# A change to a kernel

A Trainium2 kernel in raw Bass. Each change is traced through the code before it is run; then its result is given, and at the end why.

## The inputs

From the reference program:

~~~python
kernel_name = 'mk_macaron_d1_jaxref_r8_0dc3fc'
~~~

The reference program's inputs, by name, type and shape:

~~~text
L0_attn_hidden_states: float32 [16, 256, 128]
L0_attn_Wq: float32 [128, 128]
L0_attn_Wk: float32 [128, 128]
L0_attn_Wv: float32 [128, 128]
L0_attn_Wo: float32 [128, 128]
L0_ffn_gate_w: float32 [8, 128]
L0_ffn_expert_bias: float32 [8]
L0_ffn_w1: float32 [8, 128, 352]
L0_ffn_w2: float32 [8, 352, 128]
L0_ffn_w3: float32 [8, 128, 352]
~~~

## The kernel

This version passes the check below. Parts that the changes do not touch are left out, as marked.

~~~python
from contextlib import ExitStack
import concourse.bass as bass
import numpy as np
from concourse import mybir
P = 128
BATCH, SEQ, D = 16, 256, 128
HEADS, HD = 16, 8
PAIRS = HEADS // 2
EXPERTS, HIDDEN, TOP_K = 8, 352, 2
TILES = BATCH * SEQ // P
HALVES = 2
TH = TILES // HALVES
NB = BATCH // HALVES
NT = TOP_K * TH + EXPERTS - 1
NP = TOP_K * TH // 2
NS = EXPERTS - 1
NL = NP + NS
HC = -(-HIDDEN // P)
HT = HIDDEN - (HC - 1) * P
WROW = 2 * HIDDEN + HC * D
WRING = 4
# ... lines 22 to 31 stand in the diff
ROWS = 64
F32, BF16, I32 = mybir.dt.float32, mybir.dt.bfloat16, mybir.dt.int32
ALU, ACT, AX = mybir.AluOpType, mybir.ActivationFunctionType, mybir.AxisListType
C_ID, C_BEFORE, C_ONES = 0, P, 2 * P
# ... lines 36 to 39 left out
C_PART = C_SEG + EXPERTS * TH
C_TOK = C_PART + 1
C_IOTA = C_TOK + KT
C_END = C_IOTA + P
def constants():
    c = np.zeros((P, C_END), np.float32)
    c[:, C_ID:C_ID + P] = np.eye(P)
    c[:, C_BEFORE:C_BEFORE + P] = np.triu(np.ones((P, P)), 1)
    c[:, C_ONES:C_ONES + P] = 1
    c[:, C_REV:C_STEP] = EXPERTS - np.arange(EXPERTS)
    c[:, C_STEP:C_TILE] = P * np.arange(TH)
    c[:, C_TILE:C_TILE + NP] = np.arange(NP)
# ... lines 52 to 58 stand in the diff
    if value > 0:
        eng.wait_ge(sem, value)
def aside(sides, i):
    for side, ticks, settle in sides:
        advance(side, ticks, i)
        if i == settle:
            for _ in side:
                pass
def advance(side, ticks, i):
    for _ in range(ticks(i)):
        next(side, None)
def build(nc, x, xt, wq, wk, wv, wo, gate, bias, experts, consts, out):
    with ExitStack() as ctx:
        def sb(name, shape, dt=F32):
            return ctx.enter_context(nc.sbuf_tensor(name, shape, dt))
        def sem(name):
            return ctx.enter_context(nc.semaphore(name))
        X = sb("X", [P, TILES, D])
        CT = sb("CT", [P, C_END])
        WR = sb("WR", [P, WRING, WROW])
# ... lines 79 to 82 left out
        stats6 = sb("stats6", [P, TH, 6])
        mean, var, rstd, rough = ([sb(f"{n}{h}", [P, TH]) for h in range(HALVES)]
                                  for n in ("mean", "var", "rstd", "rough"))
        shift = [sb(f"shift{h}", [P, TH]) for h in range(HALVES)]
        amean, arstd = sb("amean", [P, TILES]), sb("arstd", [P, TILES])
        msum, mdiff, msq, rr = (sb(n, [P, TH]) for n in ("msum", "mdiff", "msq", "rr"))
        half_power = sb("half_power", [P, TH])
        xn = sb("xn", [P, TH, D])
# ... lines 91 to 100 left out
        coef = sb("coef", [P, TOP_K, TH])
# ... lines 102 to 108 left out
        passed = sb("passed", [P, NL, EXPERTS])
        slot_f = sb("slot_f", [P, TOP_K, TH])
        slot = [sb(f"slot{h}", [P, TOP_K, TH], I32) for h in range(HALVES)]
        expert_f = sb("expert_f", [P, NL])
        expert = [sb(f"expert{h}", [P, NL], I32) for h in range(HALVES)]
# ... lines 114 to 133 stand in the diff
        xa, xaT = sb("xa", [P, 2, D]), sb("xaT", [P, SEQ])
        split = sb("split", [P, 2, 3, SEQ], BF16)
        resid = sb("resid", [P, 2, SEQ])
        QS = [sb(f"QS{q}", [P, PAIRS, SEQ], BF16) for q in range(3)]
        KS = [sb(f"KS{q}", [P, PAIRS, SEQ], BF16) for q in range(3)]
# ... lines 139 to 148 left out
        PS = [banks[:, b, :] for b in range(8)]
        s_x = [sem(f"s_x{h}") for h in range(HALVES)]
        s_const = sem("s_const")
        s_wl = [sem(f"s_wl{r}") for r in range(WRING)]
        s_half = sem("s_half")
# ... lines 154 to 168 stand in the diff
        s_st = [sem(f"s_st{r}") for r in range(RING)]
        GC = 4
        s_gath = [[sem(f"s_gath{h}_{c}") for c in range(GC)] for h in range(HALVES)]
        s_comb = sem("s_comb")
        s_out = sem("s_out")
        s_xa, s_at, s_ate, s_qk, s_v, s_ve = (sem(n) for n in ("s_xa", "s_at", "s_ate", "s_qk", "s_v", "s_ve"))
        s_hi, s_res, s_mid, s_lo = (sem(n) for n in ("s_hi", "s_res", "s_mid", "s_lo"))
        s_wr = [sem(f"s_wr{q}") for q in range(2)]
        s_stack = [[sem(f"s_stack{q}_{c}") for c in range(2)] for q in range(3)]
        s_mrow = [sem(f"s_mrow{q}") for q in range(3)]
        s_s, s_max, s_nm, s_nmt, s_nmte = (sem(n) for n in ("s_s", "s_max", "s_nm", "s_nmt", "s_nmte"))
        s_sc, s_exp2, s_av, s_ove = (sem(n) for n in ("s_sc", "s_exp2", "s_av", "s_ove"))
        s_ot, s_on, s_ont, s_onte, s_proj, s_add = (sem(n) for n in ("s_ot", "s_on", "s_ont", "s_onte",
                                                                     "s_proj", "s_add"))
        s_wa, s_vzero = sem("s_wa"), sem("s_vzero")
        chain = [0]
        def link(eng, ins):
            chain[0] += 1
            ins.then_inc(s_dve, 1)
            eng.wait_ge(s_dve, chain[0])
        block = ctx.enter_context(nc.Block())
        def norm_stats(eng, h, tiles, mean):
            for t in range(0, TH, 4):
                for i in range(t, t + 4):
# ... lines 193 to 237 stand in the diff
            eng.wait_ge(s_lge, (1, 2, 2 + NB, 2 + BATCH)[g])
            over_e = lambda a: a.unsqueeze(2).to_broadcast([P, TH, EXPERTS])
            over_t = lambda a: a.unsqueeze(1).to_broadcast([P, TH, EXPERTS])
            rev = over_t(CT[:, C_REV:C_STEP])
            link(eng, eng.tensor_tensor(shifted[:], over_e(mean[h][:, :]), over_t(gsum), ALU.mult))
            half = raw[:, EXPERTS * (1 + h * TH):EXPERTS * (1 + (h + 1) * TH)].rearrange("p (t e) -> p t e", e=EXPERTS)
            link(eng, eng.tensor_tensor(shifted[:], half, shifted[:], ALU.subtract))
            yield
            link(eng, eng.tensor_tensor(logits[:], shifted[:], over_e(rstd[h][:, :]), ALU.mult))
# ... lines 247 to 253 stand in the diff
            link(eng, eng.reciprocal(total[:], total[:]))
            yield
            link(eng, eng.tensor_tensor(score[:], weight[:], over_e(total[:, :]), ALU.mult))
            link(eng, eng.tensor_tensor(biased[:], score[:], over_t(BIAS[:, :]), ALU.add))
# ... lines 258 to 270 left out
            link(eng, eng.tensor_tensor(taken[:].rearrange("p e t -> p t e"), chosen[:, 0], chosen[:, 1],
                                        ALU.add))
            eng.tensor_reduce(rowsum[:], taken[:], AX.X, ALU.add).then_inc(s_rowsum, 1)
            yield
            for k in range(TOP_K):
# ... lines 276 to 295 stand in the diff
            et = [P, EXPERTS, TH]
            link(eng, eng.tensor_tensor(over[:], counts.unsqueeze(2).to_broadcast(et),
                                        CT[:, C_STEP:C_TILE].unsqueeze(1).to_broadcast(et), ALU.is_gt))
            link(eng, eng.tensor_reduce(tiles_of[:], over[:], AX.X, ALU.add))
# ... lines 300 to 318 left out
            eng.scalar_tensor_tensor(limit[:], pairs_of[:], 2.0 * P, before, ALU.mult, ALU.subtract)\
               .then_inc(s_lgread, 1)
            eng.wait_ge(s_lgread, 2 * g + 1)
# ... lines 322 to 336 left out
            flat_slot = slot[h][:].rearrange("p k t -> p (k t)")
            eng.tensor_scalar(tile_of[:], flat_slot, 7, None, ALU.arith_shift_right).then_inc(s_slot, 1)
            eng.tensor_scalar(pos[:], flat_slot, P - 1, None, ALU.bitwise_and).then_inc(s_slot, 1)
            eng.wait_ge(s_slot, 2 * (g + 1))
# ... lines 341 to 362 stand in the diff
                link(eng, eng.tensor_tensor(passed[:, first:last, :],
                                            CT[:, C_TILE + first:C_TILE + last].unsqueeze(2).to_broadcast(ne),
                                            end[:, :].unsqueeze(1).to_broadcast(ne), ALU.is_ge))
            yield
# ... lines 367 to 383 stand in the diff
            flat = rows[:].rearrange("p k t d -> p (k t d)")
            if h == 0:
                eng.matmul(where[:, 0:EXPERTS], ones, GATE[:], start=True, stop=True)
            for i in range(TH):
                c = EXPERTS * (i + 1 - h)
                last = eng.matmul(where[:, c:c + EXPERTS], flat[:, (h * TH + i) * P:(h * TH + i + 1) * P], GATE[:],
# ... lines 390 to 396 stand in the diff
            wait(eng, s_lgread, 2 * g)
# ... lines 398 to 459 stand in the diff
                eng.wait_ge(s_lg, 2)
                for r in range(RING):
                    eng.wait_ge(s_st[r], stored((g + 1) * NL - 1 - (((g + 1) * NL - 1 - r) % RING)))
            if n % (KT // GC) == 0:
                wait(eng, s_comb, GC * (g - 1) + n * GC // KT + 1)
            eng.indirect_dma_start(rows[:, k, t, :], None, slots_out[h],
                                   bass.IndirectOffsetOnAxis(ap=slot[h][:, k, t:t + 1], axis=0))\
               .then_inc(s_gath[h][t * GC // TH], 16)
        def combine_part(eng, g, h, c):
            per = TH // GC
            eng.wait_ge(s_gath[h][c], 16 * TOP_K * per * (g // HALVES + 1))
            a, b = (rows[:, k, c * per:(c + 1) * per, :] for k in range(TOP_K))
            xc = X[:, h * TH + c * per:h * TH + (c + 1) * per, :]
            link(eng, eng.tensor_tensor(a, a, b, ALU.add))
            eng.scalar_tensor_tensor(xc, a, 0.5, xc, ALU.mult, ALU.add).then_inc(s_comb, 1)
# ... lines 475 to 478 left out
        def expert_sync(eng, first, last):
            lag = 2
            def weights(i):
                g, l, w, row = load_of(i)
# ... lines 483 to 485 left out
                wait(eng, s_y, i - WRING + 1)
                eng.dma_start(WR[:, i % WRING, :], experts[bass.ds(e, 1), :, :].squeeze(0))\
                   .then_inc(s_wl[i % WRING], 16)
            def rows_out(i):
                g, l, w, row = load_of(i)
# ... lines 491 to 494 left out
            for i in range(first, last + lag + 2):
                if i < last:
                    weights(i)
                if i - lag - 2 >= first:
                    rows_out(i - lag - 2)
# ... lines 500 to 506 stand in the diff
                done.then_inc(s_xt, 1)
            def up(i):
                g, l, w, row = load_of(i)
                n, x, r = w * P, xeT[:, i % 2, 0:w * P], i % WRING
                eng.wait_ge(s_wl[r], 16 * (i // WRING + 1))
                eng.wait_ge(s_xte, i + 1)
                wait(eng, s_act, i - 1)
                for c in range(HC - 1):
                    done = eng.matmul(PS[2 + 2 * (i % 2)][:, c * n:(c + 1) * n], WR[:, r, c * P:(c + 1) * P], x,
                                      start=True, stop=True)
                done.then_inc(s_u1, 1)
                wait(eng, s_hidtail, i)
                for k in range(2):
                    done = eng.matmul(PS[6][0:HT, k * n:(k + 1) * n],
                                      WR[:, r, (k + 1) * HIDDEN - HT:(k + 1) * HIDDEN], x, start=True, stop=True)
                done.then_inc(s_tail, 1)
                wait(eng, s_hid, i - 1)
                for c in range(HC - 1):
                    done = eng.matmul(PS[3 + 2 * (i % 2)][:, c * n:(c + 1) * n],
                                      WR[:, r, HIDDEN + c * P:HIDDEN + (c + 1) * P], x, start=True, stop=True)
                done.then_inc(s_u3, 1)
            def down(i):
                g, l, w, row = load_of(i)
                eng.wait_ge(s_hidtail, i + 1)
                eng.wait_ge(s_hid, i + 1)
                wait(eng, s_ye, i)
                for a in range(w):
                    for c in range(HC):
                        k = P if c < HC - 1 else HT
                        done = eng.matmul(PS[1][:, a * D:(a + 1) * D],
# ... lines 537 to 539 left out
                done.then_inc(s_y, 1)
# ... lines 541 to 549 left out
        def expert_scalar(eng, first, last, *sides):
            def turned(i):
                g, l, w, row = load_of(i)
                eng.wait_ge(s_xt, i + 1)
                wait(eng, s_u3, i - 1)
                eng.copy(xeT[:, i % 2, 0:w * P], PS[0][:, 0:w * P]).then_inc(s_xte, 1)
            turned(first)
            for i in range(first, last + 1):
                if i < last:
                    g, l, w, row = load_of(i)
                    n = w * P
                    eng.wait_ge(s_u1, i + 1)
                    wait(eng, s_hid, i - 1)
# ... lines 563 to 567 left out
                if i > first:
                    g, l, w, row = load_of(i - 1)
                    r = (i - 1) % RING
                    eng.wait_ge(s_y, i)
                    wait(eng, s_st[r], stored(i - 1 - RING))
# ... lines 573 to 589 stand in the diff
                wait(eng, s_y, i - 1)
                eng.tensor_tensor(hidT[0:HT, i % 2, 2 * n:3 * n], PS[6][0:HT, n:2 * n], act1[0:HT, i % 2, 2 * n:3 * n],
                                  ALU.mult).then_inc(s_hidtail, 1)
                eng.wait_ge(s_u3, i + 1)
                eng.wait_ge(s_act, i + 1)
                eng.tensor_tensor(hidT[:, i % 2, 0:2 * n], PS[3 + 2 * (i % 2)][:, 0:2 * n], act1[:, i % 2, 0:2 * n],
                                  ALU.mult).then_inc(s_hid, 1)
                aside(sides, i)
        scale = float(HD) ** -0.5
# ... lines 599 to 601 left out
        def attention_tensor(eng, side, ticks):
            for n in range(-3, BATCH + 1):
                ahead, nxt, now, done = (0 <= n + 3 < BATCH, 0 <= n + 1 < BATCH, 0 <= n < BATCH, 0 <= n - 1 < BATCH)
                for u in range(PAIRS):
# ... lines 606 to 619 left out
                    if ahead and u == 0:
                        m = n + 3
                        eng.wait_ge(s_xa, 2 * (m + 1))
                        wait(eng, s_ve, m)
                        wait(eng, s_nmte, n + 1)
# ... lines 625 to 727 left out
        def attention_scalar(eng, side, ticks):
            for n in range(-3, BATCH + 1):
                ahead, nxt, now, done = (0 <= n + 3 < BATCH, 0 <= n + 1 < BATCH, 0 <= n < BATCH, 0 <= n - 1 < BATCH)
                for u in range(PAIRS):
                    if now:
                        wait(eng, s_av, PAIRS // 2 * n + u // 2 - 1)
                        for k in range(2):
                            f = 2 * (PAIRS * n + u) + k
                            eng.wait_ge(s_sc, f + 1)
                            eng.activation(PT[:, u % 4, 1 - k].rearrange("p t n -> p (t n)"), PS[f % 3], ACT.Exp,
                                           scale=scale).then_inc(s_exp2, 1)
# ... lines 739 to 753 left out
                    if u == 2 and ahead:
# ... lines 755 to 758 left out
                        wait(eng, s_av, PAIRS // 2 * n)
# ... lines 760 to 763 left out
                    if u == 3 and nxt:
# ... lines 765 to 767 left out
                        eng.copy(nmT[:], PS[6][0:4 * PAIRS, :].bitcast(BF16)[:, 0:SEQ]).then_inc(s_nmte, 1)
                    if u == 6 and done:
                        eng.wait_ge(s_ont, n)
                        wait(eng, s_proj, n - 1)
# ... lines 772 to 777 left out
        def raw_read(eng, m):
            eng.wait_ge(s_lg, m + 3)
            c = EXPERTS * (1 + 2 * m)
            eng.copy(raw[:, c:c + 2 * EXPERTS], PS[6][:, SEQ:SEQ + 2 * EXPERTS]).then_inc(s_lge, 1)
        def read_values(eng, n, i):
            eng.wait_ge(s_av, PAIRS // 2 * n + 2 * (i + 1))
            wait(eng, s_ot, 2 * n)
            eng.copy(oT[:, 2 * i:2 * i + 2, :].rearrange("p c n -> p (c n)"), PS[5][:, :]).then_inc(s_ove, 1)
        def normed_pair(eng, n):
            wait(eng, s_at, n)
            for i in range(2):
# ... lines 789 to 795 stand in the diff
                for u in range(PAIRS):
                    if u == 2 and ahead:
                        eng.wait_ge(s_hi, n + 4)
                        eng.tensor_tensor(resid[:], PS[6][:, :].rearrange("p (s n) -> p s n", s=2),
                                          split[:, :, 0, :], ALU.subtract).then_inc(s_res, 1)
                    todo = maxima_of(n, u)
                    if todo is not None:
                        m, pair = todo
                        for e in range(2):
                            f = 2 * (PAIRS * m + pair) + e
                            eng.wait_ge(s_s, f + 1)
                            if pair == 0 and e == 0:
                                wait(eng, s_nm, m)
                            eng.tensor_reduce(mx[:, :, e, pair], PS[3 + e][:, :].rearrange("p (q n) -> p q n", q=2),
                                              AX.X, ALU.max).then_inc(s_max, 1)
                    if u == 2 and ahead:
                        eng.wait_ge(s_mid, n + 4)
                        eng.tensor_tensor(split[:, :, 2, :], resid[:], split[:, :, 1, :], ALU.subtract).then_inc(s_lo, 1)
                    if u == 2 and nxt:
                        eng.wait_ge(s_max, 2 * PAIRS * (n + 2))
                        wait(eng, s_nmt, n + 1)
# ... lines 817 to 819 left out
                        eng.scalar_tensor_tensor(n4[:, :, 1, :], m4, -1.0, n4[:, :, 0, :], ALU.mult,
                                                 ALU.subtract).then_inc(s_nm, 1)
                    if u in (4, 5) and done:
                        qt = u - 4
                        eng.wait_ge(s_ot, 2 * n - 1 + qt)
                        sums = PS[6][:, :].rearrange("p (a c) -> p a c", c=32)
                        link(eng, eng.reciprocal(rsum[:, qt, :], sums[:, :, HD]))
                        wait(eng, s_ont, n - 1)
                        eng.tensor_tensor(on[:, qt, :].rearrange("p (a d) -> p a d", d=HD), sums[:, :, 0:HD],
                                          rsum[:, qt, :].unsqueeze(2).to_broadcast([P, HEADS, HD]),
                                          ALU.mult).then_inc(s_on, 1)
                    if u == 6 and 0 <= n + 4 < BATCH:
                        normed_pair(eng, n + 4)
                    if u == 7 and done:
                        eng.wait_ge(s_proj, n)
# ... lines 835 to 841 stand in the diff
                    stack(eng, n + 2, 0)
                    stack(eng, n + 2, 1)
                if 0 <= n + 1 < BATCH:
                    m = n + 1
                    eng.wait_ge(s_nmte, m + 1)
                    for t in range(2):
                        eng.dma_start(QS[m % 3][STACK + t:STACK + t + ROWS + 1:ROWS],
                                      nmT[2 * PAIRS * t:2 * PAIRS * (t + 1), :]).then_inc(s_mrow[m % 3], 16)
                if n + 3 < BATCH:
# ... lines 851 to 856 left out
                    for s, reps in ((0, 2), (1, 3)):
                        parts = 6 // reps
                        eng.dma_start(flat[s, :, 0:6, :].rearrange("c (a b) n -> c a (b n)", a=reps),
                                      split[:, s, 0:parts, :].rearrange("c b n -> c (b n)").unsqueeze(1)
                                      .to_broadcast([P, reps, parts * SEQ])).then_inc(s_wr[w], 16)
                    eng.dma_start(flat[0, :, 6, :], split[:, 0, 0, :]).then_inc(s_wr[w], 16)
                    eng.dma_start(flat[1, :, 6, :], split[:, 1, 2, :]).then_inc(s_wr[w], 16)
        def stack(eng, m, c):
            q, w = m % 3, m % 2
            eng.wait_ge(s_wr[w], 64 * (m // 2 + 1))
            wait(eng, s_sc, 2 * (PAIRS * (m - 3) + 4 * (c + 1)))
            pairs = slice(4 * c, 4 * c + 4)
            for e in range(2):
                for side, dst in ((0, QS[q]), (1, KS[q])):
# ... lines 871 to 876 stand in the diff
            sp.dma_start(X[:, 0:TH, :], xv[:, 0:TH, :]).then_inc(s_x[0], 16)
            sp.dma_start(CT[:], consts).then_inc(s_const, 16)
            turned_x = rows[:].rearrange("p k t d -> p (k t d)")
# ... lines 880 to 882 left out
            sp.dma_start(BIAS[:], bias.partition_broadcast(P)).then_inc(s_const, 16)
            sp.dma_start(X[:, TH:TILES, :], xv[:, TH:TILES, :]).then_inc(s_x[1], 16)
# ... lines 885 to 891 left out
            for h in range(HALVES):
                for c in range(GC):
                    tiles = slice(h * TH + c * TH // GC, h * TH + (c + 1) * TH // GC)
                    sp.wait_ge(s_comb, GC * (HALVES + h) + c + 1)
                    sp.dma_start(ov[:, tiles, :], X[:, tiles, :]).then_inc(s_out, 16)
            sp.wait_ge(s_out, 16 * HALVES * GC)
        @block.gpsimd
        def _(pool):
            pool.memset(half_power[:], -0.5).then_inc(s_half, 1)
# ... lines 901 to 906 left out
            for q in range(4):
                pool.memset(V1[q][:, :, :, HD:32], 0.0).then_inc(s_vzero, 1)
            pool.wait_ge(s_vzero, 10)
# ... lines 910 to 954 stand in the diff
            act.copy(raw[:, 0:EXPERTS * (TH + 1)], PS[7][:, 0:EXPERTS * (TH + 1)]).then_inc(s_lge, 1)
            act.wait_ge(s_lg, 2)
            act.copy(raw[:, EXPERTS * (TH + 1):], PS[0][:, 0:EXPERTS * TH]).then_inc(s_lge, 1)
# ... lines 958 to 964 stand in the diff
            for _ in side:
                pass
            expert_scalar(act, HALVES * NL, 2 * HALVES * NL, (route_scalar(act, 3), early(2), 3 * NL - 2))
        @block.tensor
        def _(pe):
# ... lines 970 to 972 left out
            for _ in route_tensor(pe, 0):
                pass
            pe.wait_ge(s_lge, 2)
            expert_tensor(pe, 0, HALVES * NL, (route_tensor(pe, 1), early(0), NL - 2))
# ... lines 977 to 983 stand in the diff
            for _ in side:
                pass
            pe.wait_ge(s_exp2, 2 * PAIRS * BATCH)
            pe.wait_ge(s_ove, 2 * BATCH)
            pe.wait_ge(s_add, BATCH)
            pe.wait_ge(s_lge, BATCH + 2)
            expert_tensor(pe, HALVES * NL, 2 * HALVES * NL, (route_tensor(pe, 3), early(2), 3 * NL - 2))
        @block.vector
# ... lines 992 to 1021 stand in the diff
                pass
def chained(*programs):
    for p in programs:
        yield from p
def kernel(L0_attn_hidden_states, L0_attn_Wq, L0_attn_Wk, L0_attn_Wv, L0_attn_Wo, L0_ffn_gate_w,
# ... lines 1027 to 1034 left out
    def by_expert(w1, w2, w3):
# ... lines 1036 to 1039 left out
        for c in range(HC):
            part = w2[:, c * P:(c + 1) * P, :]
# ... lines 1042 to 1058 left out
~~~

## The check

Each version is built for the chip and then run in the instruction-level simulator with its race detector on. The run must end, and the outputs must be finite and agree with the reference within bounds. A version can fail by a data race, a semaphore race, a deadlock, NaN or inf, wrong values, a read of memory that it has not written, or a refusal by the build. The simulator fills memory that was never written with NaN and refuses most reads of bytes that still belong to an earlier tile. The race detector takes semaphore waits and drains, with what follows from them, as order. Queue order serves between TensorE's matmuls and transposes, except in the row-tile case below; on another engine it does not order a compute instruction's write after an earlier compute instruction's read, whatever the distance. It also counts as data races, when nothing orders them, two engines on one PSUM bank and 32-partition quadrant, reads included; two matmuls from different row tiles of one tiling mode into one bank and quadrant; and two Pool instructions in which different Q7 cores both read or both write the same 16 partitions, the cores being counted from each operand's start partition. A wait on an engine's compute instruction covers its earlier compute instructions. Most reads of SBUF or PSUM bytes last written under another tensor's name are refused, padding included.

## Change 1, to the kernel above

~~~diff
--- before.py
+++ after.py
@@ -22,10 +22,10 @@
 LN_EPS = 1e-5
 FAR = 1e30
 TWO_ONES = float(np.uint32(0x3F803F80).view(np.float32))
-SIDE = PAIRS * (NB + 1 - 2)
 RG = TH // 4
 RING = 4
-XR = 12
+XR = 16
+LEAD = 5
 KT = TOP_K * TH
 NTERM = 7
 STACK = HD * NTERM
@@ -52,7 +52,7 @@
     c[:, C_TILE + NP:C_SEG] = np.arange(NS)
     c[:, C_SEG:C_PART] = np.tile(np.arange(TH) > 0, EXPERTS)
     c[:, C_PART] = np.arange(P)
-    c[:, C_TOK:C_IOTA] = np.tile(P * (1 + np.arange(TH)), TOP_K)
+    c[:, C_TOK:C_IOTA] = P * (1 + np.arange(KT))
     c[:, C_IOTA:C_END] = np.arange(P)
     return c
 def wait(eng, sem, value):
@@ -114,20 +114,20 @@
         rows = sb("rows", [P, TOP_K, TH, D])
         pos, tile_of = sb("pos", [P, KT], I32), sb("tile_of", [P, KT], I32)
         posb, tileb = sb("posb", [P, KT], BF16), sb("tileb", [P, KT], BF16)
-        partb, rest = sb("partb", [P, 3, KT], BF16), sb("rest", [P, KT])
-        iota = sb("iota", [P, P], BF16)
-        hot = sb("hot", [P, KT, P], BF16)
-        there = sb("there", [P, KT, NT], BF16)
-        brow = sb("brow", [P, 5, KT, NT], BF16)
-        id_f, sum_f = sb("id_f", [P, NT]), sb("sum_f", [P, NT])
+        factor, offset = sb("factor", [P, TOP_K, TH]), sb("offset", [P, TOP_K, TH])
+        tokb = sb("tokb", [P, KT], BF16)
+        count = sb("count", [P, P, KT], BF16)
+        hot = sb("hot", [P, P, KT], BF16)
+        there = sb("there", [P, NT, KT], BF16)
+        brow = sb("brow", [P, 2, NT, KT], BF16)
+        id_f = sb("id_f", [P, NT])
         idx = [sb(f"idx{h}", [P, NT], I32) for h in range(HALVES)]
-        sc = [sb(f"sc{h}", [P, NT]) for h in range(HALVES)]
         xe = sb("xe", [P, XR, 2, D])
         xeT = sb("xeT", [P, 2, 2 * P])
         act1 = sb("act1", [P, 2, HC * 2 * P])
         hidT = sb("hidT", [P, 2, HC * 2 * P])
         ye = sb("ye", [P, RING, 2, D])
-        normed_rows = [nc.dram_tensor(f"normed_rows{h}", [TH * P, D], F32).ap() for h in range(HALVES)]
+        routed_rows = [nc.dram_tensor(f"routed_rows{h}", [TOP_K * TH * P, D], F32).ap() for h in range(HALVES)]
         slots_out = [nc.dram_tensor(f"slots_out{h}", [NT * P, D], F32).ap() for h in range(HALVES)]
         WQ, WK, WV, WO = (sb(n, [P, D]) for n in ("WQ", "WK", "WV", "WO"))
         identb = sb("identb", [P, P], BF16)
@@ -154,15 +154,15 @@
         s_dve = sem("s_dve")
         s_var, s_pow = sem("s_var"), sem("s_pow")
         s_xr, s_rt, s_rte, s_lg = sem("s_xr"), sem("s_rt"), sem("s_rte"), sem("s_lg")
-        s_lge, s_rstd = sem("s_lge"), sem("s_rstd")
+        s_lge = sem("s_lge")
         s_xtr = [sem(f"s_xtr{h}") for h in range(HALVES)]
         s_shift, s_exp = sem("s_shift"), sem("s_exp")
         s_rowsum, s_count = sem("s_rowsum"), sem("s_count")
         s_slot, s_expert, s_lgread = sem("s_slot"), sem("s_expert"), sem("s_lgread")
-        s_xn = [sem(f"s_xn{h}") for h in range(HALVES)]
+        s_coef = sem("s_coef")
+        s_xn = [sem(f"s_xn{c}") for c in range(RG)]
         s_hot, s_inv, s_idx = sem("s_hot"), sem("s_inv"), sem("s_idx")
         s_xe = [sem(f"s_xe{r}") for r in range(XR)]
-        s_scaled = sem("s_scaled")
         s_xt, s_xte, s_u1, s_tail, s_u3 = sem("s_xt"), sem("s_xte"), sem("s_u1"), sem("s_tail"), sem("s_u3")
         s_act, s_acttail, s_hid, s_hidtail = sem("s_act"), sem("s_acttail"), sem("s_hid"), sem("s_hidtail")
         s_y, s_ye = sem("s_y"), sem("s_ye")
@@ -193,45 +193,44 @@
                     chain[0] += 1
                     eng.bn_stats(stats6[:, i, :], tiles[:, i, :]).then_inc(s_dve, 1)
                 yield
-            yield from norm_sums(eng, h, mean)
-        def norm_sums(eng, h, mean):
+            yield from norm_sums(eng, h, slice(0, TH), mean)
+        def norm_sums(eng, h, t, mean):
             eng.wait_ge(s_dve, chain[0])
-            link(eng, eng.tensor_tensor(msum[:], stats6[:, :, 1], stats6[:, :, 4], ALU.add))
-            link(eng, eng.tensor_tensor(mdiff[:], stats6[:, :, 1], stats6[:, :, 4], ALU.subtract))
-            link(eng, eng.tensor_tensor(var[h][:], stats6[:, :, 2], stats6[:, :, 5], ALU.add))
-            yield
-            link(eng, eng.tensor_scalar(mean, msum[:], 0.5, None, ALU.mult))
-            link(eng, eng.scalar_tensor_tensor(msq[:], mdiff[:], 0.25, mdiff[:], ALU.mult, ALU.mult))
-            link(eng, eng.tensor_scalar(var[h][:], var[h][:], 1.0 / D, LN_EPS, ALU.mult, ALU.add))
-            eng.tensor_tensor(var[h][:], var[h][:], msq[:], ALU.add).then_inc(s_var, 1)
-            yield
-        def norm_root(eng, n, h, rstd, done=None):
+            link(eng, eng.tensor_tensor(msum[:, t], stats6[:, t, 1], stats6[:, t, 4], ALU.add))
+            link(eng, eng.tensor_tensor(mdiff[:, t], stats6[:, t, 1], stats6[:, t, 4], ALU.subtract))
+            link(eng, eng.tensor_tensor(var[h][:, t], stats6[:, t, 2], stats6[:, t, 5], ALU.add))
+            yield
+            link(eng, eng.tensor_scalar(mean, msum[:, t], 0.5, None, ALU.mult))
+            link(eng, eng.scalar_tensor_tensor(msq[:, t], mdiff[:, t], 0.25, mdiff[:, t], ALU.mult, ALU.mult))
+            link(eng, eng.tensor_scalar(var[h][:, t], var[h][:, t], 1.0 / D, LN_EPS, ALU.mult, ALU.add))
+            eng.tensor_tensor(var[h][:, t], var[h][:, t], msq[:, t], ALU.add).then_inc(s_var, 1)
+            yield
+        def norm_root(eng, n, h, t, rstd):
             yield
             eng.wait_ge(s_pow, n + 1)
-            link(eng, eng.tensor_tensor(rr[:], rough[h][:], rough[h][:], ALU.mult))
-            link(eng, eng.scalar_tensor_tensor(rr[:], rr[:], -0.5, var[h][:], ALU.mult, ALU.mult))
-            last = eng.scalar_tensor_tensor(rstd, rr[:], 1.5, rough[h][:], ALU.add, ALU.mult)
-            if done is None:
-                link(eng, last)
-            else:
-                last.then_inc(done, 1)
-                eng.wait_ge(done, (0, 1, 4, 5).index(n) + 1)
-            yield
-        def finish_half(eng, g, h, n):
-            for c in range(GC):
-                combine_part(eng, g, h, c)
-                yield
-                for i in range(c * TH // GC, (c + 1) * TH // GC):
-                    eng.wait_ge(s_comb, GC * g + c + 1)
+            link(eng, eng.tensor_tensor(rr[:, t], rough[h][:, t], rough[h][:, t], ALU.mult))
+            link(eng, eng.scalar_tensor_tensor(rr[:, t], rr[:, t], -0.5, var[h][:, t], ALU.mult, ALU.mult))
+            link(eng, eng.scalar_tensor_tensor(rstd, rr[:, t], 1.5, rough[h][:, t], ALU.add, ALU.mult))
+            yield
+        def finish_group(eng, q):
+            h, per = q // 2, TH // GC
+            for c in range(q % 2 * 2, q % 2 * 2 + 2):
+                combine_part(eng, h, h, c)
+                yield
+                for i in range(c * per, (c + 1) * per):
+                    eng.wait_ge(s_comb, GC * h + c + 1)
                     chain[0] += 1
                     eng.bn_stats(stats6[:, i, :], X[:, h * TH + i, :]).then_inc(s_dve, 1)
                 yield
-            tiles = slice(h * TH, (h + 1) * TH)
-            yield from norm_sums(eng, h, amean[:, tiles])
-            yield from norm_root(eng, n, h, arstd[:, tiles])
+            t = group(q)
+            tiles = slice(h * TH + t.start, h * TH + t.stop)
+            yield from norm_sums(eng, h, t, amean[:, tiles])
+            yield from norm_root(eng, 2 + q, h, t, arstd[:, tiles])
+        def group(q):
+            return slice(q % 2 * TH // 2, (q % 2 + 1) * TH // 2)
         def route_norm(eng, n, h):
             yield from norm_stats(eng, h, X[:, h * TH:(h + 1) * TH, :], mean[h][:])
-            yield from norm_root(eng, n, h, rstd[h][:], s_rstd)
+            yield from norm_root(eng, n, h, slice(0, TH), rstd[h][:])
             link(eng, eng.scalar_tensor_tensor(shift[h][:], mean[h][:], -1.0, rstd[h][:], ALU.mult, ALU.mult))
         def route_vector(eng, g, h):
             xh = X[:, h * TH:(h + 1) * TH, :]
@@ -247,7 +246,7 @@
             link(eng, eng.tensor_reduce(colmax[:], logits[:], AX.X, ALU.max))
             yield
             eng.tensor_tensor(shifted[:], logits[:], over_e(colmax[:, :]), ALU.subtract).then_inc(s_shift, 1)
-            for _ in range(10):
+            for _ in range(12):
                 yield
             eng.wait_ge(s_exp, g + 1)
             link(eng, eng.tensor_reduce(total[:], weight[:], AX.X, ALU.add))
@@ -276,20 +275,17 @@
                 link(eng, eng.tensor_tensor(picked[:, k], chosen[:, k], score[:], ALU.mult))
             yield
             link(eng, eng.tensor_reduce(coef[:], picked[:], AX.X, ALU.add))
+            over_k = lambda a: a[h][:].unsqueeze(1).to_broadcast([P, TOP_K, TH])
+            wait(eng, s_xr, KT * g)
+            eng.tensor_tensor(factor[:], coef[:], over_k(rstd), ALU.mult).then_inc(s_coef, 1)
+            eng.tensor_tensor(offset[:], coef[:], over_k(shift), ALU.mult).then_inc(s_coef, 1)
             yield
             flat = lambda a: a[:].rearrange("p e t -> p (e t)")
             link(eng, eng.tensor_tensor_scan(flat(upto), CT[:, C_SEG:C_PART], flat(taken), 0.0,
                                              ALU.mult, ALU.add))
             link(eng, eng.tensor_tensor(place[:], upto[:], taken[:], ALU.subtract))
             yield
-            flat_coef = coef[:].rearrange("p k t -> p (k t)")
-            link(eng, eng.tensor_copy(partb[:, 0], flat_coef))
-            link(eng, eng.tensor_tensor(rest[:], flat_coef, partb[:, 0], ALU.subtract))
-            link(eng, eng.tensor_copy(partb[:, 1], rest[:]))
-            yield
-            link(eng, eng.tensor_tensor(rest[:], rest[:], partb[:, 1], ALU.subtract))
-            link(eng, eng.tensor_copy(partb[:, 2], rest[:]))
-            for _ in range(7):
+            for _ in range(12):
                 yield
             eng.wait_ge(s_count, g + 1)
             before, counts = PS[7][:, 0:EXPERTS], PS[7][:, EXPERTS:2 * EXPERTS]
@@ -341,22 +337,17 @@
             link(eng, eng.tensor_copy(tileb[:], tile_of[:]))
             link(eng, eng.tensor_copy(posb[:], pos[:]))
             yield
-            link(eng, eng.tensor_tensor(there[:], tileb[:].unsqueeze(2).to_broadcast([P, KT, NT]),
-                                        iota[:, 0:NT].unsqueeze(1).to_broadcast([P, KT, NT]), ALU.is_equal))
-            yield
-            eng.tensor_tensor(brow[:, 0], there[:], CT[:, C_TOK:C_IOTA].unsqueeze(2).to_broadcast([P, KT, NT]),
-                              ALU.mult).then_inc(s_hot, 1)
+            nk = [P, NT, KT]
+            link(eng, eng.tensor_tensor(there[:], tileb[:].unsqueeze(1).to_broadcast(nk), count[:, 0:NT, :],
+                                        ALU.is_equal))
+            yield
+            eng.tensor_tensor(brow[:, 0], there[:], tokb[:].unsqueeze(1).to_broadcast(nk), ALU.mult).then_inc(s_hot, 1)
             eng.tensor_scalar(brow[:, 1], there[:], CT[:, C_PART:C_PART + 1], None, ALU.mult).then_inc(s_hot, 1)
             yield
-            for v in range(3):
-                eng.tensor_tensor(brow[:, 2 + v], there[:], partb[:, v].unsqueeze(2).to_broadcast([P, KT, NT]),
-                                  ALU.mult).then_inc(s_hot, 1)
-                yield
-            for c in range(4):
-                part = slice(c * KT // 4, (c + 1) * KT // 4)
-                shape = [P, KT // 4, P]
-                eng.tensor_tensor(hot[:, part, :], iota[:].unsqueeze(1).to_broadcast(shape),
-                                  posb[:, part].unsqueeze(2).to_broadcast(shape), ALU.is_equal).then_inc(s_hot, 1)
+            for c in range(2):
+                part = slice(c * P // 2, (c + 1) * P // 2)
+                eng.tensor_tensor(hot[:, part, :], posb[:].unsqueeze(1).to_broadcast([P, P // 2, KT]),
+                                  count[:, part, :], ALU.is_equal).then_inc(s_hot, 1)
                 yield
             for first, last, end in ((0, NP, last_pair), (NP, NL, last_single)):
                 ne = [P, last - first, EXPERTS]
@@ -367,17 +358,14 @@
             link(eng, eng.tensor_reduce(expert_f[:], passed[:], AX.X, ALU.add))
             link(eng, eng.tensor_scalar(expert_f[:], expert_f[:], float(EXPERTS - 1), None, ALU.min))
             eng.tensor_copy(expert[h][:], expert_f[:]).then_inc(s_expert, 1)
-            for _ in range(7):
+            for _ in range(18):
                 yield
             eng.wait_ge(s_inv, g + 1)
             ids = PS[7][:, 0:2 * NT].rearrange("p (v j) -> p j v", v=2)
-            link(eng, eng.tensor_reduce(id_f[:], ids, AX.X, ALU.add))
+            eng.tensor_reduce(id_f[:], ids, AX.X, ALU.add).then_inc(s_lgread, 1)
+            eng.wait_ge(s_lgread, 2 * (g + 1))
             link(eng, eng.tensor_scalar(id_f[:], id_f[:], -float(P), 0.0, ALU.add, ALU.max))
             eng.tensor_copy(idx[h][:], id_f[:]).then_inc(s_idx, 1)
-            yield
-            sums = PS[7][:, 2 * NT:5 * NT].rearrange("p (v j) -> p j v", v=3)
-            eng.tensor_reduce(sc[h][:], sums, AX.X, ALU.add).then_inc(s_lgread, 1)
-            eng.wait_ge(s_lgread, 2 * (g + 1))
             yield
         def raw_logits(eng, h, where):
             eng.wait_ge(s_xtr[h], 16)
@@ -390,7 +378,7 @@
                                   start=True, stop=True)
             last.then_inc(s_lg, 1)
         def route_tensor(eng, g):
-            for _ in range(36):
+            for _ in range(38):
                 yield
             eng.wait_ge(s_rowsum, g + 1)
             wait(eng, s_lge, min(g + 1, 2))
@@ -398,62 +386,68 @@
             eng.matmul(PS[7][:, 0:EXPERTS], CT[:, C_BEFORE:C_BEFORE + P], rowsum[:], start=True, stop=True)
             eng.matmul(PS[7][:, EXPERTS:2 * EXPERTS], ones, rowsum[:], start=True, stop=True)\
                .then_inc(s_count, 1)
-            for _ in range(24):
+            for _ in range(32):
                 yield
             eng.wait_ge(s_lgread, 2 * g + 1)
-            for c in range(4):
-                eng.wait_ge(s_hot, 9 * g + 6 + c)
-                for i in range(c * KT // 4, (c + 1) * KT // 4):
-                    last = eng.matmul(PS[7][:, 0:5 * NT], hot[:, i, :], brow[:, :, i, :],
-                                      start=i == 0, stop=i == KT - 1)
-                if c == 3:
+            eng.wait_ge(s_hot, 4 * (g + 1))
+            for i in range(KT):
+                last = eng.matmul(PS[7][:, 0:2 * NT].rearrange("p (v j) -> p v j", v=2), hot[:, :, i], brow[:, :, :, i],
+                                  start=i == 0, stop=i == KT - 1)
+                if i == KT - 1:
                     last.then_inc(s_inv, 1)
-                yield
+                if i % 8 == 7:
+                    yield
         def route_scalar(eng, g):
             for _ in range(16):
                 yield
             eng.wait_ge(s_shift, g + 1)
             eng.activation(weight[:], shifted[:], ACT.Exp).then_inc(s_exp, 1)
-            yield
+            for _ in range(22):
+                yield
             h = g % HALVES
-            if g:
-                eng.wait_ge(s_xn[(g - 1) % HALVES], 16 * RG * ((g - 1) // HALVES + 1))
-            for i in range(TH):
-                eng.activation(xn[:, i, :], X[:, h * TH + i, :], ACT.Identity, bias=shift[h][:, i:i + 1],
-                               scale=rstd[h][:, i:i + 1]).then_inc(s_xr, 1)
-                if i % 4 == 3:
-                    eng.wait_ge(s_xr, TH * g + i + 1)
-                    eng.dma_start(normed_rows[h].rearrange("(t p) d -> p t d", p=P)[:, i - 3:i + 1, :],
-                                  xn[:, i - 3:i + 1, :]).then_inc(s_xn[h], 16)
-                if i % 2 == 1:
-                    yield
-        def root_gpsimd(eng, n):
+            eng.wait_ge(s_coef, 2 * (g + 1))
+            for i in range(KT):
+                k, t = i // TH, i % TH
+                if t % 4 == 0:
+                    wait(eng, s_xn[t // 4], 16 * (TOP_K * g + k))
+                eng.activation(xn[:, t, :], X[:, h * TH + t, :], ACT.Identity, bias=offset[:, k, t:t + 1],
+                               scale=factor[:, k, t:t + 1]).then_inc(s_xr, 1)
+                if t % 4 == 3:
+                    eng.wait_ge(s_xr, KT * g + i + 1)
+                    eng.dma_start(routed_rows[h].rearrange("(t p) d -> p t d", p=P)[:, i - 3:i + 1, :],
+                                  xn[:, t - 3:t + 1, :]).then_inc(s_xn[t // 4], 16)
+                yield
+        def root_gpsimd(eng, n, h, t=slice(0, TH)):
             eng.wait_ge(s_var, n + 1)
-            eng.tensor_tensor(rough[n % 2][:], var[n % 2][:], half_power[:], ALU.pow).then_inc(s_pow, 1)
+            eng.tensor_tensor(rough[h][:, t], var[h][:, t], half_power[:, t], ALU.pow).then_inc(s_pow, 1)
         def load_of(i):
             g, j = i // NL, i % NL
             if j % 3 == 2:
                 return g, NP + j // 3, 1, (2 * NP + j // 3) * P
             l = j - (j + 1) // 3
             return g, l, 2, 2 * l * P
-        def tiles_until(i):
-            return sum(load_of(k)[2] for k in range(i + 1))
         def landed(i):
             return 16 * sum(load_of(k)[2] for k in range(i % XR, i + 1, XR))
         def stored(i):
             return 16 * sum(load_of(k)[2] for k in range(i % RING, i + 1, RING))
-        def gather_in(eng, g, j):
-            i, h = g * NL + j, g % HALVES
-            _, l, w, row = load_of(i)
-            if j == 0:
-                eng.wait_ge(s_idx, g + 1)
-                eng.wait_ge(s_xn[h], 16 * RG * (g // HALVES + 1))
-            wait(eng, s_xt, i - XR + 1)
-            for a in range(w):
-                tile = row // P + a
-                eng.indirect_dma_start(xe[:, i % XR, a, :], None, normed_rows[h],
-                                       bass.IndirectOffsetOnAxis(ap=idx[h][:, tile:tile + 1], axis=0))\
-                   .then_inc(s_xe[i % XR], 16)
+        def gathers_in(eng, g):
+            h = g % HALVES
+            eng.wait_ge(s_idx, g + 1)
+            for c in range(RG):
+                eng.wait_ge(s_xn[c], 16 * TOP_K * (g + 1))
+            for i in range(g * NL, (g + 1) * NL):
+                _, l, w, row = load_of(i)
+                wait(eng, s_xt, i - XR + 1)
+                for a in range(w):
+                    tile = row // P + a
+                    eng.indirect_dma_start(xe[:, i % XR, a, :], None, routed_rows[h],
+                                           bass.IndirectOffsetOnAxis(ap=idx[h][:, tile:tile + 1], axis=0))\
+                       .then_inc(s_xe[i % XR], 16)
+                    yield
+        def gathers_out(eng, g):
+            for n in range(KT):
+                gather_out(eng, g, n)
+                yield
         def gather_out(eng, g, n):
             h, t, k = g % HALVES, n // TOP_K, n % TOP_K
             if n == 0:
@@ -500,7 +494,7 @@
         def expert_tensor(eng, first, last, *sides):
             def turn(i):
                 g, l, w, row = load_of(i)
-                eng.wait_ge(s_scaled, tiles_until(i))
+                eng.wait_ge(s_xe[i % XR], landed(i))
                 wait(eng, s_xte, i)
                 for a in range(w):
                     done = eng.transpose(PS[0][:, a * P:(a + 1) * P], xe[:, i % XR, a, :], ident)
@@ -573,17 +567,7 @@
                     eng.copy(ye[:, r, 0:w, :].rearrange("p a d -> p (a d)"), PS[1][:, 0:w * D]).then_inc(s_ye, 1)
                 aside(sides, i)
         def expert_vector(eng, first, last, *sides):
-            def scaled(i):
-                g, l, w, row = load_of(i)
-                eng.wait_ge(s_xe[i % XR], landed(i))
-                for a in range(w):
-                    x, tile = xe[:, i % XR, a, :], row // P + a
-                    eng.tensor_scalar(x, x, sc[g % HALVES][:, tile:tile + 1], None, ALU.mult).then_inc(s_scaled, 1)
-            scaled(first)
-            scaled(first + 1)
             for i in range(first, last):
-                if i + 2 < last:
-                    scaled(i + 2)
                 g, l, w, row = load_of(i)
                 n = w * P
                 eng.wait_ge(s_acttail, i + 1)
@@ -789,7 +773,7 @@
                 t = 2 * n + i
                 eng.tensor_scalar(xa[:, i, :], X[:, t, :], amean[:, t:t + 1], arstd[:, t:t + 1],
                                   ALU.subtract, ALU.mult).then_inc(s_xa, 1)
-        def attention_vector(eng, side, ticks):
+        def attention_vector(eng, *sides):
             normed_pair(eng, 0)
             for n in range(-3, BATCH + 1):
                 ahead, nxt, now, done = (0 <= n + 3 < BATCH, 0 <= n + 1 < BATCH, 0 <= n < BATCH, 0 <= n - 1 < BATCH)
@@ -835,7 +819,7 @@
                         xb = X[:, 2 * n - 2:2 * n, :]
                         eng.tensor_tensor(xb, PS[6][:, 0:SEQ].rearrange("p (q n) -> p q n", q=2), xb,
                                           ALU.add).then_inc(s_add, 1)
-                    advance(side, ticks, PAIRS * n + u)
+                    aside(sides, PAIRS * n + u)
         def attention_sync(eng):
             for n in range(-3, BATCH):
                 if 0 <= n + 2 < BATCH:
@@ -871,6 +855,50 @@
                     eng.dma_start(dst[ROWS * e:ROWS * e + STACK, pairs, :],
                                   scratch[w, side, e, pairs].rearrange("r d t n -> (d t) r n"))\
                        .then_inc(s_stack[q][c], 16)
+        def expert_gpsimd(eng, g, ins):
+            first = g * NL
+            ins = chained(ins, gathers_in(eng, g + 1))
+            outs = gathers_out(eng, g)
+            if g == 0:
+                for _ in range(8):
+                    next(ins)
+            wanted = KT // 2 if g == 0 else KT
+            for i in range(first, first + 2 * NL):
+                wait(eng, s_xt, i + 1)
+                j = i - first
+                if j == 2:
+                    root_gpsimd(eng, (1, 7)[g // 2], 1)
+                next(ins, None)
+                if j < NL + 3 or i % 2 == 0 or wanted == 0:
+                    next(ins, None)
+                if j >= NL + 3:
+                    for _ in range(1 + (g > 0) * (i % 2)):
+                        if wanted:
+                            next(outs)
+                            wanted -= 1
+            for _ in ins:
+                pass
+            if g == 0:
+                root_gpsimd(eng, 2, 0, group(0))
+                for n in range(KT // 2, KT):
+                    wait(eng, s_max, n - KT // 2)
+                    next(outs)
+                root_gpsimd(eng, 3, 0, group(1))
+            else:
+                for _ in outs:
+                    pass
+                for _ in gathers_out(eng, g + 1):
+                    pass
+        def none(i):
+            return 0
+        def early(g):
+            return lambda i: 5 if g * NL <= i < (g + 1) * NL else 0
+        def late(g, *loads):
+            return lambda i: 2 * int(i - g * NL in loads)
+        def in_attention(i):
+            return 2 * int(i >= PAIRS * (NB + 1))
+        def from_step(first):
+            return lambda i: int(i >= first)
         @block.sync
         def _(sp):
             xv = x.rearrange("(t p) d -> p t d", p=P)
@@ -910,45 +938,20 @@
             for q in range(4):
                 pool.memset(V1[q][:, :, :, HD:HD + 1], 1.0).then_inc(s_vzero, 1)
             pool.wait_ge(s_vzero, 14)
-            root_gpsimd(pool, 0)
-            for g in (0, 2):
-                for j in range(NL):
-                    gather_in(pool, g, j)
-                    if g == 0 and j == 5:
-                        root_gpsimd(pool, 1)
-                    if g == 2 and j == XR - 1:
-                        root_gpsimd(pool, 5)
-                for j in range(XR + 2):
-                    gather_in(pool, g + 1, j)
-                n = 0
-                for j in range(XR + 2, NL):
-                    for _ in range(4):
-                        if n < KT:
-                            gather_out(pool, g, n)
-                            n += 1
-                    gather_in(pool, g + 1, j)
-                for n in range(n, KT):
-                    gather_out(pool, g, n)
-                if g == 0:
-                    root_gpsimd(pool, 2)
-                for n in range(KT):
-                    gather_out(pool, g + 1, n)
-                if g == 0:
-                    root_gpsimd(pool, 3)
-                    root_gpsimd(pool, 4)
-        def none(i):
-            return 0
-        def early(g):
-            return lambda i: 4 if g * NL <= i < (g + 1) * NL else 0
-        def late(g):
-            return lambda i: 2 * int(i - g * NL in (9, 13, 17, 21))
-        def in_attention(i):
-            if i < PAIRS * (NB + 1):
-                return int(i >= 2 * PAIRS)
-            return 2 if i >= 0 else 0
-        def idle(ticks):
-            for _ in range(ticks):
-                yield
+            root_gpsimd(pool, 0, 0)
+            expert_gpsimd(pool, 0, gathers_in(pool, 0))
+            outs = gathers_out(pool, 1)
+            for n in range(KT):
+                wait(pool, s_exp2, PAIRS * (n // (KT // 2)) * PAIRS + 2 * (n % (KT // 2)))
+                next(outs)
+                if n % (KT // 2) == KT // 2 - 1:
+                    root_gpsimd(pool, 4 + n // (KT // 2), 1, group(2 + n // (KT // 2)))
+            root_gpsimd(pool, 6, 0)
+            ins = gathers_in(pool, 2)
+            for n in range(2 * LEAD):
+                pool.wait_ge(s_exp2, min(2 * PAIRS * BATCH, 2 * PAIRS * (BATCH - 1) + 2 * n))
+                next(ins)
+            expert_gpsimd(pool, 2, ins)
         @block.scalar
         def _(act):
             act.wait_ge(s_lg, 1)
@@ -958,7 +961,7 @@
             for _ in route_scalar(act, 0):
                 pass
             expert_scalar(act, 0, HALVES * NL, (route_scalar(act, 1), early(0), NL - 2))
-            side = chained(idle(SIDE), route_scalar(act, 2))
+            side = route_scalar(act, 2)
             attention_scalar(act, side, in_attention)
             raw_turned(act, BATCH - 1)
             raw_read(act, BATCH - 1)
@@ -977,7 +980,7 @@
             pe.wait_ge(s_wa, 64)
             pe.wait_ge(s_vzero, 14)
             pe.wait_ge(s_ye, HALVES * NL)
-            side = chained(idle(SIDE), route_tensor(pe, 2))
+            side = route_tensor(pe, 2)
             attention_tensor(pe, side, in_attention)
             turn_raw(pe, BATCH - 1)
             gate_raw(pe, BATCH - 1)
@@ -992,30 +995,32 @@
         def _(dve):
             dve.wait_ge(s_const, 48)
             link(dve, dve.tensor_copy(identb[:], ident))
-            link(dve, dve.tensor_copy(iota[:], CT[:, C_IOTA:C_END]))
+            link(dve, dve.tensor_copy(tokb[:], CT[:, C_TOK:C_IOTA]))
+            link(dve, dve.tensor_copy(count[:], CT[:, C_IOTA:C_END].unsqueeze(2).to_broadcast([P, P, KT])))
             dve.wait_ge(s_x[0], 16)
             for _ in route_norm(dve, 0, 0):
                 pass
             for _ in route_vector(dve, 0, 0):
                 pass
             dve.wait_ge(s_x[1], 16)
-            done = finish_half(dve, 0, 0, 2)
+            done = finish_group(dve, 0)
             expert_vector(dve, 0, HALVES * NL,
                           (chained(route_norm(dve, 1, 1), route_vector(dve, 1, 1)), early(0), NL - 2),
-                          (done, late(1), -1))
+                          (done, late(1, 15, 21, 22), -1))
             for _ in done:
                 pass
-            side = chained(finish_half(dve, 1, 1, 3),
-                           idle(SIDE - 2 * GC - 4), route_norm(dve, 4, 0),
-                           route_vector(dve, 2, 0))
-            attention_vector(dve, side, in_attention)
+            side = chained(route_norm(dve, 6, 0), route_vector(dve, 2, 0))
+            attention_vector(dve, (finish_group(dve, 1), from_step(-4), PAIRS),
+                             (finish_group(dve, 2), from_step(2 * PAIRS + 7), 4 * PAIRS),
+                             (finish_group(dve, 3), from_step(6 * PAIRS + 7), 8 * PAIRS),
+                             (side, in_attention, PAIRS * (BATCH + 1) - 1))
             for _ in side:
                 pass
             dve.wait_ge(s_add, BATCH)
             done = combine(dve, 2, 0)
             expert_vector(dve, HALVES * NL, 2 * HALVES * NL,
-                          (chained(route_norm(dve, 5, 1), route_vector(dve, 3, 1)), early(2), 3 * NL - 2),
-                          (done, late(3), -1))
+                          (chained(route_norm(dve, 7, 1), route_vector(dve, 3, 1)), early(2), 3 * NL - 2),
+                          (done, late(3, 12, 17, 22), -1))
             for _ in done:
                 pass
             for _ in combine(dve, 3, 1):
~~~

### Trace

1. The hunks in order.
- Constants: `SIDE` goes, `XR` 12→16, `LEAD=5`; `C_TOK` becomes 128·(1+i) over KT=32.
- SBUF: `count`, `tokb`, `factor`, `offset` are new. `hot`, `there`, `brow` are reordered and `iota`, `sc`, `partb` go. DRAM `routed_rows` has 4096 rows per half.
- Semaphores: `s_coef` is new, `s_xn` is per row group, `s_rstd` and `s_scaled` go.
- `norm_sums`/`norm_root` take slices; `finish_group` replaces `finish_half`.
- `route_vector`, `route_tensor`, `route_scalar` get new delays, 4 `s_hot` steps and two PS[7] columns groups.
- `gathers_in`/`gathers_out` become generators; `turn` waits on `s_xe`; `scaled` goes.
- `expert_gpsimd`, the tick functions and the engine bodies are rewritten.

2. Sizes: TH=16, NT=39, NP=16, NL=23, KT=32. SBUF growth is xe +4096, count +8192, brow −7488, and the small ones about −724, near +4.1 KB per partition. The total cannot be formed from the printed lines.

3. Is the row id exact? `tokb` holds 128·k with k≤32, `count` and the partition number are ≤127, all exact in bf16. The id is 128(1+i)+p−128 = 128i+p with i=k·16+t. The DMA writes `routed_rows[h]` view `[:, i-3:i+1]` from `xn[:, t-3:t+1]`, the same numbering. An empty slot gives max(−128,0)=0, a valid row. The value is coef·rstd·x + coef·shift, which is what scaling afterwards gave. Closed.

4. Who orders `factor`/`offset`? ACT waits `s_coef` 2(g+1). DVE overwrites only after `wait(eng, s_xr, KT*g)`. The group of `xn` is reused after `s_xn[t//4]` ≥ 16(2g+k), so one DMA per semaphore is in flight. The gathers wait 32(g+1) on all four. Closed.

5. `s_hot`: 2 brow + 2 hot = 4 per g, and PE waits 4(g+1). PS[7]: the counts' read is `s_lgread` 2g+1, the ids' read 2g+2, and the next count matmul waits 2(g+1). The overwrite of `hot`/`brow` follows `s_inv`. Closed by these waits.

6. `xe` ring: slot i%16 is refilled after `s_xt` ≥ i−15, and `turn(i)` waits `landed(i)`. Nothing on DVE touches `xe` now, so dropping `s_scaled` loses no order.

7. `s_var`/`s_pow` numbering: DVE issues 0, 1, then groups 2,3,4,5, then 6, 7. Pool calls 0, 1 (j==2), 2, 3, 4, 5, 6, 7 with matching h. In attention, group 1 takes 8 ticks from i=−4 and ends at i=3, before `normed_pair(4)` at i=6. Group 2 runs i=23..30, before i=38. Group 3 runs 55..62, before 70. Closed.

8. Pool in attention for g=0: n=16..31 wait `s_max` ≤15. DVE has itself waited `s_max` 16 at n=−1, u=2 (i=−6), before the combine at i=−4. For g=1, `s_exp2` ≤30 is needed by DVE by i=25, and ≤94 by i=57; these are steps 14 and 46. No cycle.

9. First expert phase, outs: `wanted`=16, one each at j=26..41. Chunk 0 (8 gathers) is out at j=33, and DVE asks at j=38. Chunk 1 is out at j=41, and DVE asks at j=44. Closed.

10. Second phase: can DVE ask for a chunk of g=2 that Pool has not issued? Pool: i from 46, outs from j=26 (i=72), `1 + (g > 0) * (i % 2)` per step. Running total: i=72:1, 73:3, 77:9, 81:15, 82:16, 86:22, 87:24, 91:30. The last two come only after the loop, so after `s_xt` ≥ 92. Chunk c needs 8(c+1) gathers, since `combine_part` waits 16·2·4·2 on `s_gath[0][c]`.

11. DVE: `late(3, 12, 17, 22)` gives 2 ticks each at i=81, 86, 91 to `combine(dve, 2, 0)`. Its body is in lines 475 to 478, left out. Those four lines hold the def; a loop over GC, the call of `combine_part` and a yield would fill them exactly, but they are not printed. With one yield per chunk, i=81 takes chunks 0 and 1, and i=86 takes chunks 2 and 3. With two yields per chunk, the three points take chunks 0, 1, 2.

12. One yield: at i=81 chunk 1 needs 16 gathers, met at Pool's i=82 with `s_xt` 83. PE can still turn load 82, since DVE finished 81. At i=86 chunk 2 needs Pool's i=87, `s_xt` 88, also reachable. Chunk 3 needs all 32, hence `s_xt` 92, the turn of load 91. That turn waits `s_xte` 91, the copy by `turned(90)`, which waits `s_u3` 89. `up(88)` waits `s_hidtail` 88, which DVE gives only in i=87. DVE stands in `aside` of i=86. Pool → PE → DVE → Pool closes a cycle.

13. Two yields: chunk 2 at i=91 needs 24 gathers, out at Pool's i=87. Chunk 3 comes in the drain after the loop, when the outs are drained too. No cycle then. The regular margins of four loads fit this reading; the length of the omitted text fits the other.

14. The old Pool order issued all 32 gathers among `gather_in(3, 14..21)`, needing at most `s_xt` 78, so either form of `combine` was safe at its old points i=78, 82, 86 and 90. Passing before does not settle the number of yields.

15. Route ticks, first phase: ACT's exp is at tick 17 (i=3), and DVE's shift is about tick 11 (i=2). PE's counts come at tick 39 (i=7), its inversion at tick 71 (i=14), both settled at i=21. Pool blocks on `s_idx` 2 at j=15 with all 39 gathers of g=0 issued, so PE can go on. Closed, as far as printed yields show.

16. Weighing: values, races and counters close. The one place that can fail is the slow release of g=2's output gathers against the DVE combine at i=86, which gives a hang if `combine` yields once per chunk. The forecast is a deadlock, held with reserve because that body is not printed.

Verdict before the run: it deadlocks (chance of passing: 47 in 100).

### Result

The version deadlocked.

~~~text
DeadlockException: Deadlock detected!
simulate(): machine quiescent with 24 timeline(s) still parked — deadlock:
  Core 0: DVE waits for PL, PL waits for PE, PE waits for DVE.
  Core 0: DVE is stuck at I-13108 (TensorTensor, kernel.py:467): s_gath0_3 (Sem167) is 144 and must be >= 256. PL I-3094 (DMACopy, kernel.py:459) would add 16, but comes 1 instruction after I-3093, where PL is stuck; 6 more instructions would add to it.
  Core 0: PL is stuck at I-3093 (RegisterMove, just before kernel.py:459): s_xt (Sem149) is 89 and must be >= 90. PE I-10693 (Matmult, kernel.py:500) would add 1, but comes 5 instructions after I-10686, where PE is stuck; 2 more instructions would add to it.
  Core 0: PE is stuck at I-10686 (Matmult, ke
~~~

## Trying a fix

Step 12 found this cycle: DVE wants `s_gath0_3` at 256, has 144; Pool, 25 gathers issued, stands at `s_xt` 90 with 89. PE's line is cut. `late(3, 12, 17, 22)` is the fault; its last chunks must wait for load 91, leaving Pool's pace alone.

~~~diff
--- before.py
+++ after.py
@@ -1021,5 +1021,5 @@
             expert_vector(dve, HALVES * NL, 2 * HALVES * NL,
                           (chained(route_norm(dve, 7, 1), route_vector(dve, 3, 1)), early(2), 3 * NL - 2),
-                          (done, late(3, 12, 17, 22), -1))
+                          (done, late(3, 12, 22), -1))
             for _ in done:
                 pass
~~~

Chunks 0 and 1 stay at i=81, which the run passed. Chunks 2 and 3 move to i=91, after DVE has given every `s_hid`. PE must by then have turned load 91, so Pool reaches `s_xt` 92 and drains `outs` before it begins `gathers_out(3)`. No count or buffer changes. The remaining risk is a fault in the tail or a wrong value that the hang hid. Chance of passing: 87 in 100.

The patched version passed the check.

The run confirms that the shift of chunks 2 and 3 ends the hang; the patched version was not run on a chip. It cures the fault and gives up combining at load 86. "its last chunks must wait for load 91" is too strong: chunk 2's 24 gathers are out at i=87, so chunk 3 alone had to move. Chunk 3 need not wait for load 91 either: it must follow the DVE loads on which PE's turn of load 91 depends. The printed waits of step 12 ask for load 87, and the first safe load also rests on the order of PE's loop, which is left out. A faster release in `expert_gpsimd` is another place, untested. The chunk placement is inferred, since `combine` is left out.

## Why change 1 failed

The rule comes from the code: a blocked engine also holds back its later instructions, so a wait inside load 86 may not need progress that follows DVE's load 87. Before the change, Pool tied these gathers to the reuse of the `xe` ring, not to its own load count. The Trainium skill's page on debugging hangs names unsatisfiable semaphore waits as a cause, so a chip would hang too (not run).

The trace in hindsight. Step 12 decided it, and step 10's running total holds: carried one load further it gives the 25 gathers of the hang. Step 12 followed chunk 3 to its last need, `s_xt` 92, while the run parks Pool earlier on the same cycle, at 90. Steps 11 to 13 rested on the left-out body of `combine`; the hang in chunk 3 bears out one yield per chunk, the reading that step 11 drew from the omitted length. Step 15 also rests partly on left-out yields, and the patched version passed with that phase as it was.

To carry over. When a change slows the rate at which one engine issues work by load, tabulate its running total against each load at which another engine waits for that work. Count how many chunks the ticks at each load consume, and check that none of them needs progress that itself waits for a later instruction of the waiting engine.
